# A change to a kernel

A Trainium2 kernel in raw Bass. Each change is traced through the code before it is run; then its result is given, and at the end why.

## The inputs

From the reference program:

~~~python
kernel_name = 'mk_early_fusion_d1_tok_img768_r4_623f56'
~~~

The reference program's inputs, by name, type and shape:

~~~text
x: float32 [32, 3, 112, 112]
txt: float32 [32, 32, 192]
L0_tok_pl_w: float32 [192, 3, 16, 16]
L0_tok_pl_b: float32 [192]
L0_tok_pl_dw: float32 [192, 1, 3, 3]
L0_tok_pl_pw: float32 [192, 192, 1, 1]
L0_tok_pl_pwb: float32 [192]
L0_tok_pg_w1: float32 [192, 768, 1, 1]
L0_tok_pg_b1: float32 [192]
L0_tok_pg_dw: float32 [192, 1, 3, 3]
L0_tok_pg_pw: float32 [192, 192, 1, 1]
L0_tok_pg_pwb: float32 [192]
L0_tok_pg_w2: float32 [192, 192, 1, 1]
L0_tok_pg_b2: float32 [192]
L0_tok_alpha: float32 [1, 192, 1, 1]
L0_tok_f1_dw: float32 [192, 1, 3, 3]
L0_tok_f1_pw: float32 [192, 192, 1, 1]
L0_tok_f1_pwb: float32 [192]
L0_tok_f2_dw: float32 [192, 1, 3, 3]
L0_tok_f2_pw: float32 [192, 192, 1, 1]
L0_tok_f2_pwb: float32 [192]
L0_tok_f3_dw: float32 [192, 1, 3, 3]
L0_tok_f3_pw: float32 [192, 192, 1, 1]
L0_tok_f3_pwb: float32 [192]
L0_tok_ln_g: float32 [192]
L0_tok_ln_b: float32 [192]
L0_tok_cls: float32 [1, 1, 192]
L0_attn_w_norm1: float32 [192]
L0_attn_W_in: float32 [384, 192]
L0_attn_W_gate: float32 [384, 192]
L0_attn_W_xproj: float32 [128, 384]
L0_attn_W_dt: float32 [384, 96]
L0_attn_b_dt: float32 [384]
L0_attn_A_log: float32 [384, 16]
L0_attn_D_skip: float32 [384]
L0_attn_W_out: float32 [192, 384]
L0_attn_w_ffn_norm: float32 [192]
L0_attn_W_up: float32 [512, 192]
L0_attn_W_gate_ffn: float32 [512, 192]
L0_attn_W_down: float32 [192, 512]
L0_ffn_ln1_g: float32 [192]
L0_ffn_ln1_b: float32 [192]
L0_ffn_in_proj_w: float32 [576, 192]
L0_ffn_in_proj_b: float32 [576]
L0_ffn_out_proj_w: float32 [192, 192]
L0_ffn_out_proj_b: float32 [192]
L0_ffn_ln2_g: float32 [192]
L0_ffn_ln2_b: float32 [192]
L0_ffn_router_w: float32 [8, 192]
L0_ffn_router_b: float32 [8]
L0_ffn_w1: float32 [8, 192, 768]
L0_ffn_b1: float32 [8, 768]
L0_ffn_w2: float32 [8, 768, 192]
L0_ffn_b2: float32 [8, 192]
~~~

## The kernel

This version passes the check below. Parts that the changes do not touch are left out, as marked.

~~~python
import itertools
from contextlib import ExitStack
import numpy as np
import concourse.bass as bass
from concourse import mybir
F32 = mybir.dt.float32
BF16 = mybir.dt.bfloat16
I32 = mybir.dt.int32
ALU = mybir.AluOpType
ACT = mybir.ActivationFunctionType
AX = mybir.AxisListType
B = 32
D = 192
HD = D // 2
GRID = 7
PATCHES = GRID * GRID
TXT = 32
S = 1 + PATCHES + TXT
PIX = 256
KW = 3 * PIX
KT = KW // 128
BANK = 512
class Own:
    def __init__(self, eng, sem, base=0):
        self.eng, self.sem, self.base, self.n = eng, sem, base, 0
    def did(self, ins):
        ins.then_inc(self.sem, 1)
        self.n += 1
        return self.n
    def need(self, n):
        self.eng.wait_ge(self.sem, self.base + n)
def retire(nc, sems):
    for s in sems:
        nc.sync.sem_clear(s)
    nc.all_engine_barrier()
V_CONV_B = 0
V_DW = 3
V_F_DW = 30
V_PL_PWB = 84
V_PG_PWB = 86
V_PG_B2 = 88
V_F1_B = 90
V_F2_B = 92
V_ALPHA = 94
V_NORM1 = 96
V_FFN_NORM = 98
V_LN1_G = 100
V_LN1_B = 102
V_LN2_G = 104
V_LN2_B = 106
V_B_DT = 108
V_DSKIP = 111
V_QB = 114
V_KB = 117
V_ROW = 120
V_N = 121
def tokenizer(nc, H, xcol, w_pl, w_pg, had, pw_mix, w96, vecs, pwb_row, lng_row, lnb_row, cls_row, txt):
    CH = 4
    IM = B // CH
    NP = IM * PATCHES
    ROW = GRID + 1
    IMG = ROW * ROW
    PADC = IM * IMG
    EDGE = ROW + 1
    ROWS = IM * ROW - 1
    with ExitStack() as ctx:
        def sb(name, shape, dt=F32):
            return ctx.enter_context(nc.sbuf_tensor(name, shape, dt))
        sems = []
        def sem(name):
            sems.append(ctx.enter_context(nc.semaphore(name)))
            return sems[-1]
        wp = sb("wp", [128, 2, 3, D])
        hd = sb("hd", [128, 2, PIX])
        wc = sb("wc", [128, KT, 2 * D])
        pwm = sb("pwm", [128, 3, D])
        wf = sb("wf", [HD, 4, 2, D])
        vec = sb("vec", [128, V_N])
        gate = sb("gate", [HD, 8])
        xc = sb("xc", [128, 2, KT, NP])
        P1 = sb("P1", [128, 3, CH * PADC + 2 * EDGE])
        PF = [sb(f"PF{k}", [HD, 2, CH * PADC + 2 * EDGE]) for k in range(3)]
        D1 = sb("D1", [128, 3, IM * ROW, GRID])
        DF = [sb(f"DF{k}", [HD, 2, IM * ROW, GRID]) for k in range(3)]
        PRODUCTS = 14
        prod = sb("prod", [HD, PRODUCTS, ROWS, GRID])
        L2 = sb("L2", [HD, 2, CH, NP])
        LS = sb("LS", [HD, 2, NP])
        G2 = sb("G2", [HD, 2, NP])
        TG = sb("TG", [HD, 2, NP])
        R2 = sb("R2", [HD, 2, NP])
        T0 = P1[0:PATCHES].rearrange("p k n -> p (k n)")[:, 0:B * D].rearrange("p (b c) -> p b c", b=B)
        rows = sb("rows", [PATCHES, 3, D])
        st = sb("st", [PATCHES, IM, 6])
        mv = sb("mv", [PATCHES, B, 2])
        ve = sb("ve", [PATCHES, B])
        rs = sb("rs", [PATCHES, B])
        nh = sb("nh", [PATCHES, B])
        psC = ctx.enter_context(nc.psum_tensor("psC", [128, 3, BANK], F32))
# ... lines 100 to 106 stand in the diff
        s_loc = sem("a_loc"); s_g = sem("a_g"); s_lev = sem("a_lev"); s_gev = sem("a_gev")
        s_w2 = sem("a_w2"); s_tg = sem("a_tg"); s_h = sem("a_h")
        s_dwf = [sem(f"a_dwf{k}") for k in range(3)]
        s_prod = sem("a_prod"); s_sum = sem("a_sum")
        s_f = [sem(f"a_f{k}") for k in range(3)]
        s_r1 = sem("a_r1"); s_r2 = sem("a_r2"); s_lr = sem("a_lr"); s_t0 = sem("a_t0")
        s_mv = sem("a_mv"); s_rs = sem("a_rs"); s_t1 = sem("a_t1"); s_padp = sem("a_padp"); s_nh = sem("a_nh"); s_out = sem("a_out"); s_cls = sem("a_cls")
        s_own = sem("a_own_dve"); s_ownp = sem("a_own_pool"); s_owna = sem("a_own_act")
        def padded(p, k, c):
            v = p[:, k, EDGE + c * PADC:EDGE + (c + 1) * PADC]
            return v.rearrange("p (i r c) -> p i r c", i=IM, r=ROW)[:, :, 0:GRID, 0:GRID]
        def tap(p, k, c, t):
            off = EDGE + c * PADC + (t // 3 - 1) * ROW + t % 3 - 1
            v = p[:, k, off:off + ROWS * ROW]
            return v.rearrange("p (r c) -> p r c", c=ROW)[:, :, 0:GRID]
# ... lines 122 to 137 stand in the diff
            return sum(0 <= w_ - k_ - 1 < CH for w_ in range(w + 1) for k_ in range(3) if (w_, k_) < (w, k))
        WAVES = CH + 3
        ctx.callback(retire, nc, sems)
        block = ctx.enter_context(nc.Block())
        @block.sync
        def _(sp):
            sp.dma_start(wp[:], w_pg.rearrange("(t p) c o -> p t c o", p=128)).then_inc(s_wp, 16)
            sp.dma_start(hd[:], had.rearrange("(t p) x -> p t x", p=128)).then_inc(s_wp, 16)
            sp.dma_start(vec[:], vecs).then_inc(s_small, 16)
            for c in range(CH):
                if c >= 2:
                    sp.wait_ge(s_conv, c - 1)
                sp.dma_start(xc[:, c % 2], xcol.rearrange("(t p) n -> p t n", p=128)[:, :, c * NP:(c + 1) * NP]
                             ).then_inc(s_x[c % 2], 16)
            sp.dma_start(H[0:1, :, :], cls_row.rearrange("(a n) c -> a n c", a=1)).then_inc(s_cls, 16)
            sp.dma_start(H[1 + PATCHES:S, :, :], txt.rearrange("b t c -> t b c")).then_inc(s_cls, 16)
            for c in range(CH):
                sp.wait_ge(s_t1, c + 1)
                sp.dma_start(H[1:1 + PATCHES, c * IM:(c + 1) * IM, :], T0[:, c * IM:(c + 1) * IM, :]).then_inc(s_out, 16)
            sp.wait_ge(s_out, 16 * CH)
            sp.wait_ge(s_cls, 32)
        @block.tensor
        def _(pe):
            pe.wait_ge(s_wp, 32)
            for ch in range(3):
                for xt in range(2):
                    n = 2 * ch + xt
                    if n >= 3:
                        pe.wait_ge(s_hadv, n - 2)
                    for bt in range(2):
                        mm = pe.matmul(psC[:, n % 3, 0:D], hd[:, bt, xt * 128:(xt + 1) * 128], wp[:, bt, ch, :],
                                       start=bt == 0, stop=bt == 1)
                    mm.then_inc(s_had, 1)
            pe.wait_ge(s_hadv, 6)
            pe.wait_ge(s_wc, 32)
            def conv(c):
                pe.wait_ge(s_x[c % 2], 16 * (c // 2 + 1))
                if c >= 1:
                    pe.wait_ge(s_gelu, c)
                for t in range(3):
                    for k in range(KT):
                        mm = pe.matmul(psC[:, t, 0:NP], wc[:, k, t * 128:(t + 1) * 128], xc[:, c % 2, k, :],
                                       start=k == 0, stop=k == KT - 1)
                mm.then_inc(s_conv, 1)
            def pair(ps, w, d):
                for m in range(2):
                    for k in range(2):
                        mm = pe.matmul(ps[0:HD, m, 0:NP], w[:, k, m * HD:(m + 1) * HD], d(k),
                                       start=k == 0, stop=k == 1)
                return mm
            conv(0)
            for w in range(WAVES):
                if w + 1 < CH:
                    conv(w + 1)
                if w < CH:
                    if w == 0:
                        pe.wait_ge(s_small, 16 * 3)
                    pe.wait_ge(s_dw1, w + 1)
                    if w > 0:
                        pe.wait_ge(s_tg, w)
                    if w > 2:
                        pe.wait_ge(s_r2, w - 2)
                    for m in range(2):
                        pe.matmul(psA[0:HD, m, 0:NP], pwm[:, 0, m * HD:(m + 1) * HD], dense(D1, 0),
                                  start=True, stop=False)
                        mm = pe.matmul(psA[0:HD, m, 0:NP], pwm[0:64, 1, m * HD:(m + 1) * HD], dense(D1, 1)[0:64],
                                       start=False, stop=True)
                    mm.then_inc(s_loc, 1)
                    if w > 1:
                        pe.wait_ge(s_r1, w - 1)
                    for m in range(2):
                        pe.matmul(psB[0:HD, m, 0:NP], pwm[:, 2, m * HD:(m + 1) * HD], dense(D1, 2),
                                  start=True, stop=False)
                        mm = pe.matmul(psB[0:HD, m, 0:NP], pwm[64:128, 1, m * HD:(m + 1) * HD], dense(D1, 1)[64:128],
                                       start=False, stop=True)
                    mm.then_inc(s_g, 1)
                    pe.wait_ge(s_lev, w + 1)
                    pe.wait_ge(s_gev, w + 1)
                    pair(psA, wf[:, 0], lambda k: G2[:, k, :]).then_inc(s_w2, 1)
                if 0 <= w - 1 < CH:
                    c = w - 1
                    pe.wait_ge(s_dwf[0], c + 1)
                    pe.wait_ge(s_sum, 8 * (tiles_before(w, 0) + 1))
                    pe.wait_ge(s_gev, min(w + 1, CH))
                    if c > 0:
                        pe.wait_ge(s_r1, c)
                    pair(psB, wf[:, 1], lambda k: dense(DF[0], k)).then_inc(s_f[0], 1)
                if 0 <= w - 2 < CH:
                    c = w - 2
                    pe.wait_ge(s_dwf[1], c + 1)
                    pe.wait_ge(s_sum, 8 * (tiles_before(w, 1) + 1))
                    pe.wait_ge(s_tg, min(w + 1, CH))
                    if c > 0:
                        pe.wait_ge(s_r2, c)
                    pair(psA, wf[:, 2], lambda k: dense(DF[1], k)).then_inc(s_f[1], 1)
                if 0 <= w - 3 < CH:
                    c = w - 3
                    pe.wait_ge(s_dwf[2], c + 1)
                    pe.wait_ge(s_sum, 8 * (tiles_before(w, 2) + 1))
# ... lines 237 to 247 stand in the diff
        def _(act):
            act.dma_start(wc[:, :, 0:128], w_pl.rearrange("(t p) o -> p t o", p=128)[:, :, 0:128]).then_inc(s_wc, 16)
            act.dma_start(wc[:, :, 128:192], w_pl.rearrange("(t p) o -> p t o", p=128)[:, :, 128:192]).then_inc(s_wc, 16)
            act.dma_start(pwm[:], pw_mix).then_inc(s_small, 16)
            act.dma_start(wf[:], w96).then_inc(s_small, 16)
            for k, row in enumerate((pwb_row, lng_row, lnb_row)):
                act.dma_start(rows[:, k, :], row.rearrange("(a c) -> a c", a=1).broadcast_to([PATCHES, D])).then_inc(s_rows, 16)
            act.wait_ge(s_small, 48)
            own = Own(act, s_owna)
            n = own.did(act.activation(gate[:, 0:2], vec[0:HD, V_ALPHA:V_ALPHA + 2], ACT.Tanh))
            own.need(n)
            own.did(act.activation(gate[:, 2:4], gate[:, 0:2], ACT.Copy, bias=0.5, scale=-0.5))
            n = own.did(act.activation(gate[:, 0:2], gate[:, 0:2], ACT.Copy, bias=0.5, scale=0.5))
            own.need(n)
            for k in range(2):
                own.did(act.activation(gate[:, 4 + k:5 + k], vec[0:HD, V_PG_B2 + k:V_PG_B2 + k + 1], ACT.Copy,
                                       scale=gate[:, k:k + 1]))
                n = own.did(act.activation(gate[:, 6 + k:7 + k], vec[0:HD, V_PL_PWB + k:V_PL_PWB + k + 1], ACT.Copy,
                                           scale=gate[:, 2 + k:3 + k]))
            own.need(n)
            def gelu(c):
                act.wait_ge(s_conv, c + 1)
                if c == 0:
                    act.wait_ge(s_pad, 1)
                    act.wait_ge(s_padp, 1)
                for t in range(3):
                    i = act.activation(padded(P1, t, c), psC[:, t, 0:NP].rearrange("p (i r c) -> p i r c", i=IM, r=GRID),
                                       ACT.Gelu, bias=vec[:, V_CONV_B + t:V_CONV_B + t + 1])
                i.then_inc(s_gelu, 1)
            def weigh(k, w):
                c, n = w - k - 1, tiles_before(w, k)
                for t in range(9):
                    q = 9 * n + t
                    if q >= PRODUCTS:
                        n_, t_ = divmod(q - PRODUCTS, 9)
                        act.wait_ge(s_sum, 8 * n_ + max(t_, 1))
                    col = V_F_DW + 18 * k + 9 + t
                    act.activation(prod[:, q % PRODUCTS], tap(PF[k], 1, c, t), ACT.Copy, scale=vec[0:HD, col:col + 1]).then_inc(s_prod, 1)
            gelu(0)
            for w in range(WAVES):
                if w + 1 < CH:
                    gelu(w + 1)
                if 0 <= w - 1 < CH:
                    act.wait_ge(s_h, w)
                    weigh(0, w)
                if 0 <= w - 2 < CH:
                    act.wait_ge(s_r1, w - 1)
                    weigh(1, w)
                if 0 <= w - 3 < CH:
                    act.wait_ge(s_lr, w - 2)
                    weigh(2, w)
                if w < CH:
                    act.wait_ge(s_loc, w + 1)
                    if w > 0:
                        act.wait_ge(s_h, w)
                        act.wait_ge(s_w2, w)
                    for k in range(2):
                        act.activation(L2[:, k, w, :], psA[0:HD, k, 0:NP], ACT.Identity,
                                       bias=vec[0:HD, V_PL_PWB + k:V_PL_PWB + k + 1])
                        i = act.activation(LS[:, k, :], psA[0:HD, k, 0:NP], ACT.Identity,
                                           bias=gate[:, 6 + k:7 + k], scale=gate[:, 2 + k:3 + k])
                    i.then_inc(s_lev, 1)
                    act.wait_ge(s_g, w + 1)
                    for k in range(2):
                        i = act.activation(G2[:, k, :], psB[0:HD, k, 0:NP], ACT.Gelu,
                                           bias=vec[0:HD, V_PG_PWB + k:V_PG_PWB + k + 1])
                    i.then_inc(s_gev, 1)
                    act.wait_ge(s_w2, w + 1)
                    for k in range(2):
                        i = act.activation(TG[:, k, :], psA[0:HD, k, 0:NP], ACT.Identity,
                                           bias=gate[:, 4 + k:5 + k], scale=gate[:, k:k + 1])
                    i.then_inc(s_tg, 1)
                if 0 <= w - 1 < CH:
                    c = w - 1
                    act.wait_ge(s_f[0], c + 1)
                    for k in range(2):
                        i = act.activation(padded(PF[1], k, c),
                                           psB[0:HD, k, 0:NP].rearrange("p (i r c) -> p i r c", i=IM, r=GRID),
                                           ACT.Relu, bias=vec[0:HD, V_F1_B + k:V_F1_B + k + 1])
                    i.then_inc(s_r1, 1)
                if 0 <= w - 2 < CH:
                    c = w - 2
                    act.wait_ge(s_f[1], c + 1)
                    if c > 0:
                        act.wait_ge(s_lr, c)
                    for k in range(2):
                        i = act.activation(R2[:, k, :], psA[0:HD, k, 0:NP], ACT.Relu,
                                           bias=vec[0:HD, V_F2_B + k:V_F2_B + k + 1])
                    i.then_inc(s_r2, 1)
        @block.vector
        def _(v):
            own = Own(v, s_own)
            v.memset(P1[:], 0.0).then_inc(s_pad, 1)
            for n in range(6):
                v.wait_ge(s_had, n + 1)
                v.tensor_copy(wc[:, n, 256:384], psC[:, n % 3, 0:128])
                v.tensor_copy(wc[:, n, 192:256], psC[:, n % 3, 128:192]).then_inc(s_hadv, 1)
            v.wait_ge(s_small, 48)
            v.wait_ge(s_rows, 48)
# ... lines 347 to 353 stand in the diff
                    i = own.did(v.bn_stats(st[:, b % IM, :], T0[:, b, :]))
                own.need(i)
                for b in range(c * IM, (c + 1) * IM):
                    v.bn_aggr(mv[:, b, :], st[:, b % IM, :]).then_inc(s_mv, 1)
            def norm_rows(c):
                v.wait_ge(s_rs, c + 1)
                for b in range(c * IM, (c + 1) * IM):
                    i = own.did(v.tensor_scalar(T0[:, b, :], T0[:, b, :], mv[:, b, 0:1], rs[:, b:b + 1], ALU.subtract, ALU.mult))
                own.need(i)
                t = T0[:, c * IM:(c + 1) * IM, :]
                i = own.did(v.tensor_tensor(t, t, rows[:, 1:2, :].broadcast_to([PATCHES, IM, D]), ALU.mult))
                own.need(i)
                v.tensor_tensor(t, t, rows[:, 2:3, :].broadcast_to([PATCHES, IM, D]), ALU.add).then_inc(s_t1, 1)
            v.memset(nh[:], -0.5).then_inc(s_nh, 1)
            for w in range(WAVES):
                if w < CH:
                    v.wait_ge(s_gelu, w + 1)
                    if w > 0:
                        v.wait_ge(s_g, w)
                    dw(v, own, P1, D1, range(3), w, V_DW, s_dw1)
                if 0 <= w - 1 < CH:
                    v.wait_ge(s_h, w)
                    if w > 1:
                        v.wait_ge(s_f[0], w - 1)
                    dw(v, own, PF[0], DF[0], (0,), w - 1, V_F_DW, s_dwf[0])
                if 0 <= w - 4:
                    take_rows(w - 4)
                if 0 <= w - 2 < CH:
                    v.wait_ge(s_r1, w - 1)
                    if w > 2:
                        v.wait_ge(s_f[1], w - 2)
                    dw(v, own, PF[1], DF[1], (0,), w - 2, V_F_DW + 18, s_dwf[1])
                if 0 <= w - 3 < CH:
                    c = w - 3
                    v.wait_ge(s_lr, c + 1)
                    if c > 0:
                        v.wait_ge(s_f[2], c * IM // 2)
                    dw(v, own, PF[2], DF[2], (0,), c, V_F_DW + 36, s_dwf[2])
                if 0 <= w - 5:
                    norm_rows(w - 5)
            take_rows(CH - 1)
            norm_rows(CH - 2)
            norm_rows(CH - 1)
        @block.gpsimd
        def _(g):
            own = Own(g, s_ownp)
            def roots(c):
                g.wait_ge(s_mv, (c + 1) * IM)
                a = slice(c * IM, (c + 1) * IM)
                n = own.did(g.tensor_scalar(ve[:, a], mv[:, a, 1], 1e-5, None, ALU.add))
                own.need(n)
                g.tensor_tensor(rs[:, a], ve[:, a], nh[:, a], ALU.pow).then_inc(s_rs, 1)
            def add_up(k, w):
                n = tiles_before(w, k)
                out = DF[k][:, 1, 0:ROWS, :]
                for t in range(1, 9):
                    if t > 1:
                        g.wait_ge(s_sum, 8 * n + t - 1)
                    g.wait_ge(s_prod, 9 * n + t + 1)
                    a = prod[:, 9 * n % PRODUCTS] if t == 1 else out
                    g.tensor_tensor(out, a, prod[:, (9 * n + t) % PRODUCTS], ALU.add).then_inc(s_sum, 1)
            for p in PF:
                i = g.memset(p[:], 0.0)
            i.then_inc(s_padp, 1)
            g.wait_ge(s_padp, 1)
            g.wait_ge(s_small, 48)
            g.wait_ge(s_nh, 1)
            for w in range(WAVES):
                for k in range(3):
                    if 0 <= w - k - 1 < CH:
                        if w - k - 1 > 0:
                            g.wait_ge(s_f[k], (w - k - 1) * (IM // 2 if k == 2 else 1))
                        add_up(k, w)
                if 0 <= w - 4:
                    roots(w - 4)
                if w < CH:
                    g.wait_ge(s_tg, w + 1)
                    for k in range(2):
                        i = g.tensor_tensor(padded(PF[0], k, w), LS[:, k, :].rearrange("p (i r c) -> p i r c", i=IM, r=GRID),
                                            TG[:, k, :].rearrange("p (i r c) -> p i r c", i=IM, r=GRID), ALU.add)
                    i.then_inc(s_h, 1)
                if 0 <= w - 2 < CH:
                    c = w - 2
                    g.wait_ge(s_r2, c + 1)
                    for k in range(2):
                        i = g.tensor_tensor(padded(PF[2], k, c), L2[:, k, c, :].rearrange("p (i r c) -> p i r c", i=IM, r=GRID),
                                            R2[:, k, :].rearrange("p (i r c) -> p i r c", i=IM, r=GRID), ALU.add)
# ... lines 441 to 444 left out
ROUNDS = B // G
# ... lines 446 to 454 left out
BUCKET_ROWS = EXPERTS * CAP + 8 * 128
def row_stats(nc, tag, H, eps2, r1, r12, mv, nh, loads, fills):
    with ExitStack() as ctx:
        def sem(name):
            return ctx.enter_context(nc.semaphore(name))
# ... lines 460 to 475 left out
        def _(g):
# ... lines 477 to 479 left out
            n = own.did(g.tensor_scalar(r1[:], mv[:, :, 1], 1e-5, None, ALU.add))
            n = own.did(g.tensor_scalar(r12[:], mv[:, :, 1], 1.0 + eps2, 1e-5 * eps2, ALU.mult, ALU.add))
            own.need(n)
            g.wait_ge(s_nh, 1)
            a = slice(0, 2 * G)
            n = own.did(g.tensor_tensor(r12[:, a], r12[:, a], nh[:, a], ALU.pow))
            own.need(n)
# ... lines 487 to 490 left out
def at_least(eng, sem, value):
    if not isinstance(value, int) or value > 0:
        eng.wait_ge(sem, value)
def mamba(nc, H, w_zg, w_x, w_dt, a_log, w_o, w_ug, w_dn, vecs, onehot, eye, b_d, xs):
    with ExitStack() as ctx:
        def sb(name, shape, dt=F32):
            return ctx.enter_context(nc.sbuf_tensor(name, shape, dt))
        def sem(name):
            return ctx.enter_context(nc.semaphore(name))
# ... lines 500 to 503 left out
        A = sb("A", [128, NI, STATE]); vec = sb("b_vec", [128, V_N])
# ... lines 505 to 507 left out
        def loads(sp):
            for dst, src in ((wzg, w_zg), (wx, w_x), (wdt, w_dt), (A, a_log), (wo, w_o), (wug, w_ug), (wdn, w_dn),
                             (vec, vecs), (oh, onehot), (ident, eye)):
                sp.dma_start(dst[:], src).then_inc(s_w, 16)
# ... lines 512 to 553 left out
        def program(engine, scan_first, step, pre, post, finish=lambda last: None, side_first=False):
            def turn(i, par, s, last, has_post, has_pre):
                if not side_first:
                    step(i, par, s, last)
                if has_post:
                    post(i - 1, 1 - par, s, None if last else i + 1)
                if has_pre:
                    pre(i + 1, 1 - par, s, i - 1 if has_post else None)
                if side_first:
                    step(i, par, s, last)
# ... lines 564 to 572 left out
            last = ROUNDS - 1
            for s in range(STATE):
                turn(last, 1, s, True, True, False)
            finish(last)
            for s in range(STATE):
                post(last, 1, s, None)
        @block.sync
        def _(sp):
            for j in range(ROUNDS):
# ... lines 582 to 593 left out
                part = BUCKET_ROWS // ROUNDS
                sp.dma_start(xs[j * part:(j + 1) * part, :].rearrange("(n p) c -> p n c", p=128),
                             zero[:].rearrange("p (a c) -> p a c", a=1).broadcast_to([128, part // 128, RW])).then_inc(s_zf, 16)
# ... lines 597 to 600 left out
        def _(pe):
# ... lines 602 to 617 left out
            def turn(src, names, done, mine, other):
                for k in range(2):
                    free(names[k], mine, other)
                    for q in range(G):
                        mm = pe.transpose(ps[0:HD, bank(names[k]), q * S:(q + 1) * S], src[:, q, k * HD:(k + 1) * HD],
# ... lines 623 to 706 left out
            def step(i, par, s, last):
                if not last or s + 2 < STATE:
# ... lines 709 to 712 left out
        def _(act):
# ... lines 714 to 722 left out
            def softplus_in(j, m):
                act.wait_ge(s_dtp, j * 3 + (m + 1))
                act.activation(rl[:, m, :], ps[:, bank(f"D{m}"), 0:N], ACT.Relu, bias=vec[:, V_B_DT + m:V_B_DT + m + 1])
                act.activation(ax[:, m, :], ps[:, bank(f"D{m}"), 0:N], ACT.Abs, bias=vec[:, V_B_DT + m:V_B_DT + m + 1]).then_inc(s_xd, 1)
            def pre(j, par, s, other):
# ... lines 728 to 734 left out
                if s == 2:
                    for k in range(2):
                        act.wait_ge(s_tr, j * 2 + (k + 1))
                        act.activation(hT[:, k, :], ps[0:HD, bank(f"RT{k}"), 0:N], ACT.Identity, bias=0.0,
                                       scale=vec[0:HD, V_NORM1 + k:V_NORM1 + k + 1]).then_inc(s_hT, 1)
# ... lines 740 to 773 left out
            def post(p, par, s, other):
# ... lines 775 to 787 left out
                if s == 7:
                    for k in range(2):
                        act.wait_ge(s_tr2, p * 2 + (k + 1))
                        act.activation(hfT[:, k, :], ps[0:HD, bank(f"PT{k}"), 0:N], ACT.Identity, bias=0.0,
                                       scale=vec[0:HD, V_FFN_NORM + k:V_FFN_NORM + k + 1]).then_inc(s_hfT, 1)
# ... lines 793 to 810 left out
            def step(i, par, s, last):
                if not last or s + 2 < STATE:
# ... lines 813 to 815 left out
        def _(v):
# ... lines 817 to 820 left out
            v.tensor_scalar(wzg[:, :, 0, :], wzg[:, :, 0, :], 0.5, None, ALU.mult).then_inc(s_cst, 1)
            v.sem_inc(s_H, 2)
            def pre(j, par, s, other):
                if s in (3, 4, 5):
# ... lines 825 to 827 left out
                    v.scalar_tensor_tensor(z[:, par, m * N:(m + 1) * N], sg[:, m, :], 1.0, ps[:, bank(f"RI{m}"), 0:N],
                                           ALU.add, ALU.mult).then_inc(s_z, 1)
# ... lines 830 to 833 left out
            def drain(p, par):
                v.wait_ge(s_ys, p * STATE + STATE)
                for h, m, a, b in ((0, 0, 0, N), (0, 1, N, HALF), (1, 1, HALF, 2 * N), (1, 2, 2 * N, 3 * N)):
                    n = v.scalar_tensor_tensor(y[:, a:b], z[:, par, a:b], vec[:, V_DSKIP + m:V_DSKIP + m + 1],
                                               ps[:, BANK_Y + h, a - h * HALF:b - h * HALF], ALU.mult, ALU.add)
                n.then_inc(s_y, 1)
            def post(p, par, s, other):
# ... lines 841 to 846 left out
                if s in (10, 11, 12, 13):
                    m = s - 10
                    v.wait_ge(s_th, p * 4 + (m + 1))
                    v.scalar_tensor_tensor(th[:, m % 2, :], th[:, m % 2, :], 1.0, ps[:, bank(f"G{m}"), 0:N], ALU.add, ALU.mult).then_inc(s_tv, 1)
                    v.wait_ge(s_tv, p * 4 + (m + 1))
                    v.wait_ge(s_up, p * 4 + (m + 1))
                    v.scalar_tensor_tensor(av[:, m, :], th[:, m % 2, :], 0.5, ps[:, bank(f"U{m}"), 0:N], ALU.mult, ALU.mult).then_inc(s_av, 1)
# ... lines 854 to 859 left out
            def scan(i, t):
                for h in range(2):
# ... lines 862 to 866 left out
                    v.tensor_tensor_scan(f2(hs[:, t % LONG])[:, c], ps[:, BANK_A + h, 0:HALF], f2(Bx[:, t % RING])[:, c],
                                         0.0, ALU.mult, ALU.add).then_inc(s_scan, 1)
            def first():
                scan(0, 0)
            def step(i, par, s, last):
                v.wait_ge(s_scan, 2 * (i * STATE + s) + 2)
                v.wait_ge(s_pc, i * STATE + (s + 1))
                v.tensor_tensor(hs[:, s % LONG], hs[:, s % LONG],
                                ps[:, BANK_C + s % 2, 0:N].rearrange("p (a n) -> p a n", a=1).broadcast_to([128, NI, N]),
                                ALU.mult).then_inc(s_hc, 1)
                if s == 0 and (not isinstance(i, int) or i > 0):
                    drain(i - 1, 1 - par)
                if not last or s + 1 < STATE:
                    scan(i, s + 1)
            program(v, first, step, pre, post, lambda last: drain(last, 1))
            v.wait_ge(s_H, 2 * ROUNDS + 2)
        @block.gpsimd
        def _(g):
# ... lines 885 to 887 left out
            n = own.did(g.tensor_scalar(negm[:], mv[:, :, 0], -1.0, None, ALU.mult))
            own.need(n)
            for a, first_cols in ((slice(0, 2 * G), True), (slice(2 * G, B), False)):
                if not first_cols:
                    n = own.did(g.tensor_tensor(r12[:, a], r12[:, a], nh[:, a], ALU.pow))
                    own.need(n)
                own.did(g.tensor_tensor(nb12[:, a], r12[:, a], negm[:, a], ALU.mult))
                n = own.did(g.tensor_tensor(r1[:, a], r1[:, a], nh[:, a], ALU.pow))
                own.need(n)
                g.tensor_tensor(nb1[:, a], r1[:, a], negm[:, a], ALU.mult).then_inc(s_r1, 1)
            def pre(j, par, s, other):
# ... lines 899 to 908 left out
                if s == 11:
                    g.wait_ge(s_dt, j + 1)
                    g.tensor_tensor(f2(dtz[:, par]), f2(dt[:, par]), z[:, par, :], ALU.mult).then_inc(s_dtz, 1)
# ... lines 912 to 921 left out
            def inputs(i, par, t):
# ... lines 923 to 928 left out
                g.tensor_tensor(Bx[:, t % RING], dtz[:, p],
                                Bb[:, p, t % STATE, :].rearrange("p (a n) -> p a n", a=1).broadcast_to([128, NI, N]),
                                ALU.mult).then_inc(s_bx, 1)
# ... lines 932 to 934 left out
            def step(i, par, s, last):
                if not last or s + AHEAD < STATE:
# ... lines 937 to 944 left out
def attention(nc, H, out, xs, W1, W2, te, to, ident, vec, w_qk, w_v, w_ao, w_r, rows_c, vecs, eye, cst, w1d, w2d):
    with ExitStack() as ctx:
        def sb(name, shape, dt=F32):
            return ctx.enter_context(nc.sbuf_tensor(name, shape, dt))
        def sem(name):
            return ctx.enter_context(nc.semaphore(name))
        mv = sb("c_mv", [S, B, 2]); r1 = sb("c_r1", [S, B]); r12 = sb("c_r12", [S, B])
        wqk = sb("wqk", [HD, 2, 6, 128]); wv = sb("wv", [HD, 2, D]); wao = sb("wao", [HD, 2, D]); wr = sb("wr", [HD, 2, EXPERTS])
        bro = sb("bro", [S, 2 * D + EXPERTS]); cs = sb("c_cst", [S, cst.shape[1]])
# ... lines 954 to 959 left out
        def loads(sp):
            for dst, src in ((wqk, w_qk), (wv, w_v), (wao, w_ao), (vec, vecs), (ident, eye), (wr, w_r), (cs, cst)):
                sp.dma_start(dst[:], src).then_inc(s_w, 16)
# ... lines 963 to 1035 left out
        def _(pe):
# ... lines 1037 to 1047 left out
            def turn(src, names, done, i):
                for k in range(2):
                    free(names[k], i)
                    for q in range(G):
                        mm = pe.transpose(ps[0:HD, bank(names[k]), q * S:(q + 1) * S], src[:, q, k * HD:(k + 1) * HD],
# ... lines 1053 to 1146 left out
        def _(act):
            act.wait_ge(s_w, 128)
            act.wait_ge(s_cst, 4)
            act.activation(qb[:], vec[:, V_QB:V_QB + 3], ACT.Copy, scale=0.25).then_inc(s_qb, 1)
            act.wait_ge(s_qb, 1)
            def front(j, par, q):
                if q == 0:
                    for k in range(2):
                        act.wait_ge(s_tr, j * 2 + (k + 1))
                        act.activation(x2T[:, k, :], ps[0:HD, bank(f"RT{k}"), 0:N], ACT.Identity,
                                       bias=vec[0:HD, V_LN1_B + k:V_LN1_B + k + 1],
                                       scale=vec[0:HD, V_LN1_G + k:V_LN1_G + k + 1]).then_inc(s_x2T, 1)
# ... lines 1159 to 1163 left out
                for m_ in {1: (0,), 2: (1, 2)}.get(q, ()):
                    act.wait_ge(s_k, j * 3 + (m_ + 1))
                    for h in range(4):
                        c = slice(32 * h, 32 * h + 32)
                        a = act.activation(kB[c, par, m_, :, h, :], ps[c, bank(f"K{m_}"), 0:N].rearrange("p (g s) -> p g s", g=G),
                                           ACT.Identity, bias=vec[c, V_KB + m_:V_KB + m_ + 1])
                    a.then_inc(s_kT, 1)
            def route(i, par, q):
                if q == 0 and is_round(i - 2):
                    for k in range(2):
                        act.wait_ge(s_nt, (i - 2) * 2 + (k + 1))
                        act.activation(xnT[:, k, :], ps[0:HD, bank(f"NT{k}"), 0:N], ACT.Identity,
                                       bias=vec[0:HD, V_LN2_B + k:V_LN2_B + k + 1],
                                       scale=vec[0:HD, V_LN2_G + k:V_LN2_G + k + 1]).then_inc(s_xnT, 1)
# ... lines 1178 to 1195 left out
        def _(v):
# ... lines 1197 to 1211 left out
            def rows_in(j):
                for c in range(G):
                    h_, m_, b = rows_of(j, c)
                    n = v.tensor_scalar(x2[:, c, :], h_, m_, r12[:, b], ALU.subtract, ALU.mult)
                n.then_inc(s_x2, 1)
            def step(i, par, q):
# ... lines 1218 to 1228 left out
                if behind(i, q, 2):
# ... lines 1230 to 1234 left out
                    v.tensor_tensor(ao[:, c % 2], o[:, :, 0:DH], rc[:, c % 2].rearrange("p (h a) -> p h a", a=1).broadcast_to([S, HEADS, DH]),
                                    ALU.mult).then_inc(s_ao, 1)
# ... lines 1237 to 1248 left out
                if behind(i, q, 2):
# ... lines 1250 to 1253 left out
                    v.tensor_scalar(x[:, c % 2, :], h_, m_, r1[:, b], ALU.subtract, ALU.mult).then_inc(s_x, 1)
# ... lines 1255 to 1257 left out
            def norm(p, par, q):
                if q == 2:
# ... lines 1260 to 1262 left out
                    for c in range(G):
                        n = own.did(v.bn_stats(st[:, c, :], XN[:, par, c, :]))
                    own.need(n)
                    v.sem_inc(s_step, 1)
                    for c in range(G):
                        n = own.did(v.bn_aggr(mg[:, c, :], st[:, c, :]))
                    own.need(n)
# ... lines 1270 to 1274 left out
            def col(a):
                return a.rearrange("p (b a) -> p b a", a=1).broadcast_to(W)
            def normed(p, par):
# ... lines 1278 to 1280 left out
                for c in range(G):
                    v.tensor_scalar(XS[:, par, c, 0:D], XN[:, par, c, :], mg[:, c, 0:1], rr[:, c:c + 1], ALU.subtract, ALU.mult)
                v.tensor_copy(XS[:, par, :, D + EXPERTS:D + EXPERTS + 1],
                              token[:, bass.ds(p * G, G)].rearrange("p (b a) -> p b a", a=1)).then_inc(s_xn, 1)
            def pick(p):
                own = Own(v, s_pick, p * K_PICK)
                def do(ins):
                    own.need(own.did(ins))
                v.wait_ge(s_L, p + 1)
                do(v.tensor_reduce(m[0][:], L[:], AX.X, ALU.max))
                do(v.tensor_tensor(eq[:], L[:], col(m[0][:]), ALU.is_equal))
                do(v.scalar_tensor_tensor(tt[:], eq[:], -float(EXPERTS), ie, ALU.mult, ALU.add))
                do(v.tensor_reduce(it[:], tt[:], AX.X, ALU.min))
                do(v.tensor_tensor(sel[0][:], tt[:], col(it[:]), ALU.is_equal))
                do(v.scalar_tensor_tensor(l2[:], sel[0][:], -3.0e38, L[:], ALU.mult, ALU.add))
# ... lines 1296 to 1298 left out
            def rank(p, par):
                own = Own(v, s_rank, p * K_RANK)
                def do(ins):
                    own.need(own.did(ins))
                do(v.tensor_tensor(eq[:], l2[:], col(m[1][:]), ALU.is_equal))
                do(v.scalar_tensor_tensor(tt[:], eq[:], -float(EXPERTS), ie, ALU.mult, ALU.add))
                do(v.tensor_reduce(it[:], tt[:], AX.X, ALU.min))
                do(v.tensor_tensor(sel[1][:], tt[:], col(it[:]), ALU.is_equal))
# ... lines 1307 to 1309 left out
                do(v.tensor_tensor_scan(inc[:].rearrange("p e q -> p (e q)"), keep, Mx[:].rearrange("p e q -> p (e q)"),
                                        0.0, ALU.mult, ALU.add))
# ... lines 1312 to 1315 left out
                own.did(v.tensor_tensor(gt[0][:], sel[0][:], col(gs[0][:]), ALU.mult))
                do(v.tensor_tensor(gs[1][:], e2[:], gs[0][:], ALU.mult))
                do(v.tensor_tensor(gt[1][:], sel[1][:], col(gs[1][:]), ALU.mult))
                do(v.tensor_tensor(XS[:, par, :, D:D + EXPERTS], gt[0][:], gt[1][:], ALU.add))
                assert own.n == K_RANK, own.n
            def place(p):
# ... lines 1322 to 1326 left out
                own.did(v.tensor_tensor(eq[:], sel[0][:], sl[:], ALU.mult))
                n = own.did(v.tensor_tensor(tt[:], sel[1][:], sl[:], ALU.mult))
                own.need(n)
                own.did(v.tensor_reduce(sf[:, 0, :], eq[:], AX.X, ALU.add))
                n = own.did(v.tensor_reduce(sf[:, 1, :], tt[:], AX.X, ALU.add))
                own.need(n)
# ... lines 1333 to 1346 left out
            def table():
                own = Own(v, s_table)
                def do(ins):
                    own.need(own.did(ins))
# ... lines 1351 to 1355 left out
                do(v.tensor_tensor_scan(ct[:], ones[0:1, 0:EXPERTS], nt[:], 0.0, ALU.mult, ALU.add))
                own.did(v.memset(hop[:], 0.0))
                do(v.tensor_tensor(le, ct[:].rearrange("p (a e) -> p a e", a=1).broadcast_to(TW),
                                   iota_t[0:1].rearrange("p (t a) -> p t a", a=1).broadcast_to(TW), ALU.is_le))
                own.did(v.tensor_scalar(hop[:, 0:EXPERTS - 1], nt[:, 0:EXPERTS - 1], -128.0, float(CAP), ALU.mult, ALU.add))
                do(v.tensor_reduce(tf[:], le, AX.X, ALU.add))
                own.did(v.tensor_scalar(te[:], tf[:], float(EXPERTS - 1), None, ALU.min))
                do(v.tensor_tensor(le, le, hop[:].rearrange("p (a e) -> p a e", a=1).broadcast_to(TW), ALU.mult))
                do(v.tensor_reduce(tf[:], le, AX.X, ALU.add))
                do(v.scalar_tensor_tensor(tf[:], iota_t[0:1], 128.0, tf[:], ALU.mult, ALU.add))
# ... lines 1366 to 1399 left out
def experts(nc, out, W1, W2, te, to, ident, vec, xs, b2d):
    with ExitStack() as ctx:
        def sb(name, shape, dt=F32):
            return ctx.enter_context(nc.sbuf_tensor(name, shape, dt))
        def sem(name):
            return ctx.enter_context(nc.semaphore(name))
# ... lines 1406 to 1499 left out
        def _(act):
            act.dma_start(b2[:], b2d.rearrange("(a e) d -> a e d", a=1).broadcast_to([128, EXPERTS, D])).then_inc(s_b2, 16)
            act.wait_ge(s_cst, 1)
            def affine(j, p):
                act.wait_ge(s_tx, j + 1)
                for k in range(2):
                    a = act.activation(xT[0:HD, p, k, :], ps[0:HD, 0, k * 128:(k + 1) * 128], ACT.Identity,
                                       bias=vec[0:HD, V_LN2_B + k:V_LN2_B + k + 1], scale=vec[0:HD, V_LN2_G + k:V_LN2_G + k + 1])
# ... lines 1508 to 1522 left out
        def _(v):
# ... lines 1524 to 1531 left out
            def step(j, p4):
# ... lines 1533 to 1541 left out
                if is_tile(j - 1):
# ... lines 1543 to 1548 left out
                    v.tensor_tensor(dest[:, 1 - p:2 - p], tail[:, t, EXPERTS:EXPERTS + 1], vec[:, V_ROW:V_ROW + 1], ALU.max)
                    v.wait_ge(s_yb, j)
                    v.tensor_scalar(yt[:, 1 - p, :], yb[:, 1 - p, :], tail[:, t, bass.ds(e_out, 1)], None, ALU.mult).then_inc(s_yt, 1)
# ... lines 1552 to 1564 left out
def _halves(a):
    import numpy as np
    a = np.asarray(a).reshape(192, -1)
    out = np.zeros((128, 2 * a.shape[1]), a.dtype)
    out[0:96, 0:a.shape[1]] = a[0:96]
    out[0:96, a.shape[1]:] = a[96:192]
# ... lines 1571 to 1575 left out
def _haar():
# ... lines 1577 to 1579 left out
    for level in range(4):
        pair = (bands >> (2 * (3 - level))) & 3
        wide, high = pair >> 1, pair & 1
        row, col = (pixels // 16 >> level) & 1, (pixels % 16 >> level) & 1
        odd = odd + high[:, None] * row[None, :] + wide[:, None] * col[None, :]
    return np.where(odd % 2 == 1, -0.0625, 0.0625).astype(np.float32)
def _heads(a):
    import numpy as np
    a = np.asarray(a).reshape(12, 16, -1)
    out = np.zeros((12, 32, a.shape[2]), a.dtype)
    out[:, 0:16] = a
    return out.reshape(384, -1)
def _layout(x):
# ... lines 1593 to 1614 left out
    rows = lambda w, p: w.T.reshape(-1, p, w.shape[0]).transpose(1, 0, 2)
# ... lines 1616 to 1636 left out
    before = np.triu(np.ones((s, s), f32), 1)
# ... lines 1638 to 1644 left out
def program(nc, io):
    xs = nc.dram_tensor("buckets", (BUCKET_ROWS, RW), F32, kind="Internal").ap()
    b_d = nc.dram_tensor("b_rows", (2, STATE, N), F32, kind="Internal").ap()
    with nc.sbuf_tensor("H", [S, B, D], F32) as H:
# ... lines 1649 to 1652 left out
        with (nc.sbuf_tensor("W1", [HD + 1, 2, EXPERTS, DFF], F32) as W1, nc.sbuf_tensor("W2", [128, KF, EXPERTS, D], F32) as W2,
              nc.sbuf_tensor("te", [1, TILES + 1], I32) as te, nc.sbuf_tensor("to", [1, TILES + 1], I32) as to,
              nc.sbuf_tensor("m_id", [128, 128], F32) as ident, nc.sbuf_tensor("m_vec", [128, V_N], F32) as vec):
            attention(nc, H, io["out"], xs, W1, W2, te, to, ident, vec, io["w_qk"], io["w_v"], io["w_ao"], io["w_r"],
                      io["rows_c"], io["vecs"], io["eye"], io["cst"], io["w1d"], io["w2d"])
            experts(nc, io["out"], W1, W2, te, to, ident, vec, xs, io["b2d"])
def kernel(**inputs):
# ... lines 1660 to 1663 left out
    io = {name: nc.dram_tensor(f"in_{name}", a.shape, mybir.dt.from_np(a.dtype), kind="ExternalInput").ap()
# ... lines 1665 to 1669 left out
~~~

## The check

Each version is built for the chip and then run in the instruction-level simulator with its race detector on. The run must end, and the outputs must be finite and agree with the reference within bounds. A version can fail by a data race, a semaphore race, a deadlock, NaN or inf, wrong values, a read of memory that it has not written, or a refusal by the build. The simulator fills memory that was never written with NaN and refuses most reads of bytes that still belong to an earlier tile. The race detector takes semaphore waits and drains, with what follows from them, as order. Queue order serves between TensorE's matmuls and transposes, except in the row-tile case below; on another engine it does not order a compute instruction's write after an earlier compute instruction's read, whatever the distance. It also counts as data races, when nothing orders them, two engines on one PSUM bank and 32-partition quadrant, reads included; two matmuls from different row tiles of one tiling mode into one bank and quadrant; and two Pool instructions in which different Q7 cores both read or both write the same 16 partitions, the cores being counted from each operand's start partition. A wait on an engine's compute instruction covers its earlier compute instructions. Most reads of SBUF or PSUM bytes last written under another tensor's name are refused, padding included.

## Change 1, to the kernel above

~~~diff
--- before.py
+++ after.py
@@ -100,7 +100,7 @@
         psA = ctx.enter_context(nc.psum_tensor("psA", [128, 2, BANK], F32))
         psB = ctx.enter_context(nc.psum_tensor("psB", [128, 2, BANK], F32))
         psF = ctx.enter_context(nc.psum_tensor("psF", [128, BANK], F32))
-        f3_bank = [psC[0:PATCHES, 0, 0:2 * D], psC[0:PATCHES, 1, 0:2 * D], psC[0:PATCHES, 2, 0:2 * D], psF[0:PATCHES, 0:2 * D]]
+        f3_bank = [psC[0:PATCHES, 0, 0:2 * D], psC[0:PATCHES, 1, 0:2 * D], psC[0:PATCHES, 2, 0:2 * D]]
         s_wp = sem("a_wp"); s_small = sem("a_small"); s_wc = sem("a_wc"); s_x = [sem("a_x0"), sem("a_x1")]
         s_pad = sem("a_pad"); s_had = sem("a_had"); s_hadv = sem("a_hadv"); s_rows = sem("a_rows")
         s_conv = sem("a_conv"); s_gelu = sem("a_gelu"); s_dw1 = sem("a_dw1")
@@ -122,16 +122,19 @@
         def dense(d, k):
             return d[:, k].rearrange("p (i r) c -> p i (r c)", r=ROW)[:, :, 0:PATCHES]
         def dw(eng, own, src, dst, tiles, c, col, done):
-            last = {}
-            for t in range(9):
-                for k in tiles:
-                    out, w = dst[:, k, 0:ROWS, :], vec[0:src.shape[0], col + 9 * k + t:col + 9 * k + t + 1]
+            part = src.shape[0]
+            acc = psF[0:part, 0:ROWS * GRID].rearrange("p (r c) -> p r c", c=GRID)
+            for k in tiles:
+                for t in range(9):
+                    w = vec[0:part, col + 9 * k + t:col + 9 * k + t + 1]
+                    if own.n:
+                        own.need(own.n)
                     if t == 0:
-                        i = eng.tensor_scalar(out, tap(src, k, c, t), w, None, ALU.mult)
+                        i = eng.tensor_scalar(acc, tap(src, k, c, t), w, None, ALU.mult)
                     else:
-                        own.need(last[k])
-                        i = eng.scalar_tensor_tensor(out, tap(src, k, c, t), w, out, ALU.mult, ALU.add)
-                    last[k] = own.did(i)
+                        i = eng.scalar_tensor_tensor(dst[:, k, 0:ROWS, :] if t == 8 else acc, tap(src, k, c, t), w, acc,
+                                                     ALU.mult, ALU.add)
+                    own.did(i)
             own.need(own.n)
             eng.sem_inc(done, 1)
         def tiles_before(w, k):
@@ -237,11 +240,11 @@
                     if c == 0:
                         pe.wait_ge(s_gelu, CH)
                     for n in range(c * IM // 2, (c + 1) * IM // 2):
-                        if n >= 4:
-                            pe.wait_ge(s_t0, n - 3)
+                        if n >= 3:
+                            pe.wait_ge(s_t0, n - 2)
                         for j in range(2):
                             for k in range(2):
-                                mm = pe.matmul(f3_bank[n % 4][:, j * D:(j + 1) * D], dense(DF[2], k)[:, 2 * n + j - c * IM, :],
+                                mm = pe.matmul(f3_bank[n % 3][:, j * D:(j + 1) * D], dense(DF[2], k)[:, 2 * n + j - c * IM, :],
                                                wf[:, 3, k, :], start=k == 0, stop=k == 1)
                         mm.then_inc(s_f[2], 1)
         @block.scalar
@@ -347,7 +350,7 @@
             def take_rows(c):
                 for n in range(c * IM // 2, (c + 1) * IM // 2):
                     v.wait_ge(s_f[2], n + 1)
-                    v.tensor_tensor(T0[:, 2 * n:2 * n + 2, :], f3_bank[n % 4].rearrange("p (j c) -> p j c", j=2),
+                    v.tensor_tensor(T0[:, 2 * n:2 * n + 2, :], f3_bank[n % 3].rearrange("p (j c) -> p j c", j=2),
                                     rows[:, 0:1, :].broadcast_to([PATCHES, 2, D]), ALU.add).then_inc(s_t0, 1)
                 v.wait_ge(s_t0, (c + 1) * IM // 2)
                 for b in range(c * IM, (c + 1) * IM):
~~~

### Trace

1. The diff in order.
 - `f3_bank` loses its fourth entry `psF[0:PATCHES, 0:2 * D]`; the three `psC` banks remain.
 - `dw` is rewritten. The running sum goes into `acc`, a view of `psF`, the loops become k outer and t inner, each instruction first waits on `own.n`, and only t == 8 writes `dst`.
 - PE's third projection waits `s_t0 >= n - 2` for n >= 3 and writes `f3_bank[n % 3]`.
 - `take_rows` reads `f3_bank[n % 3]`.

2. Sizes. IM = 32/4 = 8, ROW = 8, ROWS = 8·8 − 1 = 63, GRID = 7. So `acc` is `psF[0:part, 0:441]`, viewed as [part, 63, 7], which is 1764 bytes and fits one 2048-byte bank. `tap` slices 63·8 columns and keeps 7 of every 8, giving [part, 63, 7]. `dst[:, k, 0:ROWS, :]` is also 63 by 7. The shapes agree for part = 128 (P1) and part = 96 (PF). No new tensor is allocated.

3. Is each new operand legal? At t = 0, `tensor_scalar` reads SBUF and writes fp32 PSUM. At t = 1..7, `scalar_tensor_tensor` reads `tap` from SBUF and `acc` from PSUM, and writes PSUM. At t = 8 the output is SBUF. The Trainium skill's PSUM page allows a VectorE instruction one tensor input from PSUM, without counting pointer scalars, and requires 4-byte writes. Each form has one PSUM tensor and fp32 data. All operands start at partition 0, so the quadrant rule for two SBUF inputs is not reached.

4. Is `acc` written before it is read? Tap 0 covers all 441 columns and all `part` partitions under the name `psF`. The later taps of that tile read exactly those. After a 128-partition P1 tile, a 96-partition PF tile rewrites its own 96 at t = 0. No stale value is read.

5. Are the nine taps and successive tiles ordered on VectorE? `if own.n: own.need(own.n)` precedes each instruction. In the first call, w = 0, k = 0, t = 0, own.n is 0 and the wait is skipped, but nothing has touched `acc`. The next instruction waits for 1, and so on; k = 1, t = 0 waits for 9, covering the t = 8 read of `acc` by k = 0. The last tap of k = 2 is number 27, and `own.need(own.n)` waits for it before `eng.sem_inc(done, 1)`. Intervening `own.did` calls in `take_rows` and `norm_rows` only raise the same count, so the first tap of a later `dw` waits for all of them. Every write after read on `acc` has a completed wait before it.

6. Does another engine touch `psF`? Its earlier users were PE through `f3_bank[3]` and VectorE in `take_rows`; both now use index n % 3, hence `psC`. ScalarE reads `psA`, `psB` and `psC`. GpSimd's printed operands are all SBUF. So `psF` belongs to VectorE alone, and no bank collision arises from `acc`.

7. Is writing `dst` at t = 8 still guarded? The waits sit before the call: `s_g` for D1, `s_f[0]`, `s_f[1]` and `s_f[2]` for DF. A write that now comes later than tap 0 remains behind them. The s_g matmuls follow the s_loc matmuls on PE, so `s_g >= w` covers both D1 readers. The GpSimd half, `DF[k][:, 1]`, is disjoint from `DF[k][:, 0]`.

8. Third-projection bank reuse. For n = 3 the bank is 0, last read by `take_rows` at n = 0, whose increment makes `s_t0` = 1 = n − 2. For n = 7 the bank is 1, last read at n = 4, giving 5. For n = 15 the bank is 0, last read at n = 12, giving 13. The first use of the three banks follows `pe.wait_ge(s_gelu, CH)`, so conv's readers are done. While VectorE reads bank n % 3, PE writes another bank until that read increments.

9. Does the tighter ring deadlock? In wave 3, PE issues n = 0..2 and then blocks at n = 3 on `s_t0 >= 1`, where four banks previously let it finish. `take_rows(0)` is in VectorE's wave 4, after `dw(PF[0])` for c = 3, which needs `s_h >= 4` and `s_f[0] >= 3`. PE's f[0] for c = 2 is issued in wave 3 before the third projection. `s_h` = 4 is GpSimd's wave 3, which needs `s_tg` = 4; that follows PE's `s_w2` = 4, also earlier in wave 3. GpSimd's wave-3 sums need `s_f[0] >= 2` and `s_f[1] >= 1`, from wave 2 or earlier. So `take_rows(0)` reaches n = 0, increments, and PE continues.

10. Middle and last waves. GpSimd's `add_up(2, 4)` waits `s_f[2] >= 4`, released once n = 3 runs, and VectorE does not need it before `take_rows(0)`. After `take_rows(0)`, VectorE's wave-4 dw of PF[2] also needs `s_f[2] >= 4`, which `take_rows` has already waited for. PE then runs n = 4..6 on `s_t0` = 2..4 and blocks at n = 7 for 5. VectorE's wave 5 begins with `take_rows(1)`, needing only `s_f[2] >= 5`. Its wave-5 dw of PF[2] waits `s_f[2] >= 8`, after that. n = 11 needs 9, from `take_rows(2)`, first in wave 6; the wave-5 `norm_rows(0)` ahead of it needs `roots(0)`, which follows `add_up(2, 4)` and needs nothing blocked. n = 15 needs 13, from `take_rows(3)` after the loop. Before it, `norm_rows(1)` needs `roots(1)` in GpSimd's wave 5, behind `add_up(2, 5)` waiting `s_f[2] >= 8`, already met. No cycle appears. The final `roots` call lies in left-out lines and is untouched by the diff.

11. Do the values change? Each tile keeps the same tap order 0..8 and the same multiply-add, and fp32 PSUM holds the partial sums. Swapping the k and t loops does not mix tiles. T0 still aliases P1, and its first write in wave 4 follows the wave-3 dw, which ended in `own.need(own.n)`.

12. Forecast: the riskiest access is the n = 3 matmul into psC bank 0, closed by `pe.wait_ge(s_t0, n - 2)`, with progress shown in step 9; the shared `acc` is closed by `own.need(own.n)`. No fault was found, so the version is expected to pass.

Verdict before the run: it passes the check (chance of passing: 91 in 100).

### Result

The version passed the check. It also gave the right result on a Trainium2 chip.

## Why change 1 passed

A near version failed with a data race:

~~~text
RaceCondition: Single-core race (core 0)
WRITE(psF) without proper synchronization with prior op READ(psF) which is DVE instruction #23, but this WRITE is only synchronized with DVE instructions through #22.
Prior Instruction I-757 : DVE TensorScalarPtr wait:S[a_own_dve]>=8 out=[dt.float32@D1_set:[[1344, 128], [1, 441]]] in=[dt.float32@P1_set+18:[[6198, 128], [8, 63], [1, 7]], dt.float32@vec_set+11:[[121, 128], [1, 1]], dt.float32@psF_set:[[512, 128], [1, 441]]] op0=AluOpType.mult reverse0=False op1=AluOpType.add reverse1=False apply_transpose=False is_tensor_scalar_addr=False is_scalar_tensor_tensor=True is_tensor_tensor_scan=False negate_second_output=False  update:S[a_own_dve]++1
[cut]
~~~

From that version to this one:

~~~diff
--- before.py
+++ after.py
@@ -128,8 +128,9 @@
                 for t in range(9):
                     w = vec[0:part, col + 9 * k + t:col + 9 * k + t + 1]
+                    if own.n:
+                        own.need(own.n)
                     if t == 0:
                         i = eng.tensor_scalar(acc, tap(src, k, c, t), w, None, ALU.mult)
                     else:
-                        own.need(own.n)
                         i = eng.scalar_tensor_tensor(dst[:, k, 0:ROWS, :] if t == 8 else acc, tap(src, k, c, t), w, acc,
                                                      ALU.mult, ALU.add)
~~~

The shared `acc` in `psF` is the weak place: with `for k in tiles:` outermost, every tile of `dw` reuses the one bank. The tile's last tap, t == 8, reads `acc` and writes `dst`; the next tile's t == 0 `tensor_scalar` overwrites `acc`. That is a write after a read on VectorE, and by the check's stated rule queue order does not order it.

Here `if own.n:` and `own.need(own.n)` stand before the branch, so tap 0 of tile k = 1 in the first call waits for 9, the count of tile 0's last tap.

The near version kept `own.need(own.n)` inside the `else`, so tap 0 waited for nothing. Its message fits. The prior instruction writes `D1`, reads `psF`, and carries `wait:S[a_own_dve]>=8`: it is the ninth instruction of the first tile. The engine's last wait before the `WRITE(psF)` was therefore for 8, which leaves that ninth instruction, DVE #23, uncovered: "only synchronized with DVE instructions through #22". The message cuts off before naming the writer; the tap 0 of k = 1 is the likely one.

Whether the near version would go wrong on a chip is not run; the skill pages report a stale same-engine read after write on VectorE, not this write after read.

The trace in hindsight. The forecast was right. Step 5 decided it: it took the k = 1, t = 0 wait for 9 and named the t = 8 read of `acc` by k = 0 that it covers, the very pair the near version's message points at. Recounted, 9 taps per tile and 27 in the first call agree. The pass settles the progress argued in steps 9 and 10 for the simulator, and the run on the chip gave the right result as well. Step 10 left the final `roots` call to lines not printed, and step 6 spoke only of GpSimd's printed operands.

To carry over. When several tiles in turn share one accumulator on VectorE, check that the first, overwriting instruction of each tile waits for the completion of the previous tile's last read, not only that the accumulating taps wait on each other.
